# A change to a kernel

A Trainium2 kernel in Tile for eight cores. Each change is traced through the code before it is run; then its result is given, and at the end why.

## The inputs

From the reference program:

~~~python
kernel_name = 'mk_audio_tower_d1_tok_audfeat1024_r4_675259'
~~~

The reference program's inputs, by name, type and shape, before any split over the cores:

~~~text
x: bfloat16 [8, 750, 256]
L0_tok_W: bfloat16 [256, 768]
L0_tok_b: bfloat16 [256]
L0_attn_Wk: bfloat16 [256, 256]
L0_attn_Wq: bfloat16 [256, 256]
L0_attn_Wv: bfloat16 [256, 256]
L0_attn_Wp: bfloat16 [256, 256]
L0_attn_bp: bfloat16 [256]
L0_ffn_w1: bfloat16 [4, 256, 1024]
L0_ffn_b1: bfloat16 [4, 1024]
L0_ffn_w2: bfloat16 [4, 1024, 256]
L0_ffn_b2: bfloat16 [4, 256]
L0_ffn_wr: bfloat16 [256, 4]
L0_ffn_br: bfloat16 [4]
~~~

## The kernel

This version passes the check below.

~~~python
import numpy as np
import ml_dtypes
import concourse.bass as bass
import concourse.tile as tile
from concourse import mybir
from concourse.libnrt import PhysicalAddress, get_dma_mask_from_physical, logical_to_physical_core_id
BF = mybir.dt.bfloat16
F32 = mybir.dt.float32
ACT = mybir.ActivationFunctionType
ALU = mybir.AluOpType
AX = mybir.AxisListType
ENG = mybir.EngineType
T = 744
TS = [128, 128, 128, 128, 128, 104]
Q0 = [0, 384]
QN = [384, 360]
EXP_SET = "natural_log_exp_and_others"
GELU_SET = "gelu_and_others"
def input_shard_spec():
    return {"x": (("core_a", "core_b", "hbm"), None, None)}
def _consts():
    ident = np.eye(128, dtype=np.float32)
    mix = np.zeros((3, 128, 128), np.float32)
    onesp = np.zeros((3, 128, 128), np.float32)
    for k in range(3):
        for a in range(4):
            for b in range(4):
                if a != b:
                    mix[k, 32 * a, 32 * b + k] = 1.0
        for b in range(4):
            onesp[k, 0:4, 32 * b + k] = 1.0
    row0 = np.zeros((128, 128), np.float32)
    row0[0, :] = 1.0
    return np.concatenate([ident, row0, *mix, *onesp], axis=1).astype(ml_dtypes.bfloat16)
def _cf():
    p = np.arange(128)
    even = ((p % 32) < 16).astype(np.float32)
    tri = np.zeros((4, 4), np.float32)
    for e in range(4):
        for j in range(e):
            tri[e, j] = 1.0
    eps = np.full((128, 1), 1e-5, np.float32)
    hm = (p[:, None] // 16 == np.arange(8)[None, :]).astype(np.float32)
    return np.concatenate(
        [even[:, None], 1 - even[:, None], np.tile(tri.reshape(1, 16), (128, 1)), eps, hm], axis=1
    ).astype(np.float32)
def kernel(tc, ins, outs):
    nc = tc.nc
    out = outs[0]
    x = ins["x"]
    V, S, G, PE = nc.vector, nc.scalar, nc.gpsimd, nc.tensor
    cdram = nc.inline_tensor(_consts(), name="kconst_bf")
    cfdram = nc.inline_tensor(_cf(), name="kconst_f")
    with (
        tc.sbuf_pool(name="per", bufs=1) as per,
        tc.sbuf_pool(name="work", bufs=2) as work,
        tc.sbuf_pool(name="slow", bufs=1) as slow,
        tc.psum_pool(name="psS", bufs=2) as psS,
        tc.psum_pool(name="psO", bufs=1) as psO,
        tc.psum_pool(name="psM", bufs=1) as psM,
        tc.psum_pool(name="psF", bufs=2) as psF,
    ):
        cb = per.tile([128, 8, 128], BF, name="cb")
        cf = per.tile([128, 27], F32, name="cf")
        xs = per.tile([128, 6, 256], BF, name="xs")
        tw = per.tile([128, 2, 768], BF, name="tw")
        aw = per.tile([128, 4, 2, 256], BF, name="aw")
        w1 = [per.tile([128, 2, 1024], BF, name=f"w1_{e}") for e in range(4)]
        w2 = [per.tile([128, 8, 256], BF, name=f"w2_{e}") for e in range(4)]
        b1r = per.tile([32, 128], BF, name="b1r")
        b2r = per.tile([4, 256], BF, name="b2r")
        wr = per.tile([128, 2, 4], BF, name="wr")
        bb = per.tile([128, 2, 256], BF, name="bb")
        bbc = per.tile([128, 256], BF, name="bbc")
        bpb = per.tile([128, 256], BF, name="bpb")
        brb = per.tile([128, 4], BF, name="brb")
        xT = [per.tile([128, 2, 512], BF, name="xTa"), per.tile([128, 2, 384], BF, name="xTb")]
        twT = per.tile([128, 6, 256], BF, name="twT")
        awT = [per.tile([128, 2, 256], BF, name=f"awT{i}") for i in range(4)]
        h = [per.tile([128, 256], F32, name=f"h{i}") for i in range(6)]
        h2 = [per.tile([128, 256], F32, name=f"hr{i}") for i in range(6)]
        lgs = [per.tile([128, 3, 4], F32, name=f"lgs{i}") for i in range(2)]
        sels = [per.tile([128, 3, 4], F32, name=f"sels{i}") for i in range(2)]
        anchor = [per.tile([128, 1], F32, name=f"anc{i}") for i in range(2)]
        hn = [per.tile([128, 3, 256], BF, name=f"hn{i}") for i in range(2)]
        hnT = [per.tile([128, 2, 384], BF, name=f"hnT{i}") for i in range(2)]
        qT = [per.tile([128, 2, 384], BF, name=f"qT{i}") for i in range(2)]
        kM = [per.tile([128, 2, 8, 384], BF, name=f"kM{i}") for i in range(2)]
        v1 = [per.tile([128, 3, 16, 17], BF, name=f"v1_{i}") for i in range(2)]
        b1c = per.tile([128, 32], F32, name="b1c")
        gpad = per.tile([128, 32], BF, name="gpad")
        cg = per.tile([128, 256], BF, name="cg")
        dmat = per.tile([128, 3, 256], BF, name="dmat")
        y = [per.tile([128, 3, 256], BF, name=f"y{i}") for i in range(2)]
        yT = [per.tile([128, 2, 384], BF, name=f"yT{i}") for i in range(2)]
        xnT = [per.tile([128, 2, 384], BF, name=f"xnT{i}") for i in range(2)]
        gt = [per.tile([128, 3, 4], F32, name=f"gt{i}") for i in range(2)]
        gp = [per.tile([128, 4, 32], BF, name=f"gp{i}") for i in range(2)]
        ot = [per.tile([128, 3, 256], BF, name=f"ot{i}") for i in range(2)]
        hT = [[per.tile([128, 8, 384], BF, name=f"hT{e}")] for e in range(4)]
        rcs = [per.tile([128, 2, 3, 8, 1], F32, name=f"rc{i}") for i in range(2)]
        flag = [per.tile([1, 1], mybir.dt.int32, name=f"flag{i}") for i in range(2)]
        Pt = [per.tile([128, 2, 384], BF, name=f"P{i}") for i in range(8)]
        pcount = [0]
        every = per.tile([128, 7, 6, 256], BF, name="every")
        warm = per.tile([128, 512], BF, name="warm")
        V.memset(warm[:], 0.0)
        nc.sync.dma_start(xs[:, 0:2, :], x[0, 0:256, :].rearrange("(t p) d -> p t d", p=128))
        nc.scalar.dma_start(cb[:, 0:2, :], cdram[:, 0:256].rearrange("p (k c) -> p k c", c=128))
        nc.sync.dma_start(xs[:, 2:4, :], x[0, 256:512, :].rearrange("(t p) d -> p t d", p=128))
        nc.scalar.dma_start(tw[:], ins["L0_tok_W"][:, :].rearrange("(c p) d -> p c d", p=128))
        nc.scalar.dma_start(b1r[:], ins["L0_ffn_b1"][:, :].rearrange("e (m p) -> (e m) p", p=128))
        for i, n in ((0, "Wq"), (1, "Wk"), (2, "Wv"), (3, "Wp")):
            nc.sync.dma_start(aw[:, i, :, :], ins["L0_attn_" + n][:, :].rearrange("(c p) d -> p c d", p=128))
        V.memset(bb[:], 0.0)
        G.dma_start(cf[:], cfdram[:, :])
        nc.sync.dma_start(bb[0:1, 0, :], ins["L0_tok_b"][:].unsqueeze(0))
        nc.sync.dma_start(xs[:, 4, :], x[0, 512:640, :])
        nc.sync.dma_start(xs[0:110, 5, :], x[0, 640:750, :])
        nc.sync.dma_start(bb[0:1, 1, :], ins["L0_attn_bp"][:].unsqueeze(0))
        nc.sync.dma_start(bbc[:], ins["L0_tok_b"][:].unsqueeze(0).broadcast_to([128, 256]))
        nc.sync.dma_start(wr[:], ins["L0_ffn_wr"][:, :].rearrange("(c p) e -> p c e", p=128))
        nc.sync.dma_start(brb[:], ins["L0_ffn_br"][:].unsqueeze(0).broadcast_to([128, 4]))
        for e in range(4):
            nc.sync.dma_start(w1[e][:], ins["L0_ffn_w1"][e, :, :].rearrange("(c p) h -> p c h", p=128))
        nc.sync.dma_start(bpb[:], ins["L0_attn_bp"][:].unsqueeze(0).broadcast_to([128, 256]))
        nc.sync.dma_start(b2r[:], ins["L0_ffn_b2"][:, :])
        nc.sync.dma_start(cb[:, 2:8, :], cdram[:, 256:1024].rearrange("p (k c) -> p k c", c=128))
        for e in range(4):
            nc.sync.dma_start(w2[e][:], ins["L0_ffn_w2"][e, :, :].rearrange("(m p) d -> p m d", p=128))
        ident = cb[:, 0, :]
        row0 = cb[:, 1, :]
        onesc = per.tile([128, 1], BF, name="onesc")
        V.memset(onesc[:], 1.0)
        V.memset(v1[0][:, :, :, 16:17], 1.0)
        V.memset(v1[1][:, :, :, 16:17], 1.0)
        for P in Pt:
            G.memset(P[:, :, 232:384], 0.0)
        G.memset(gp[0][:], 0.0)
        G.memset(gp[1][:], 0.0)
        G.memset(ot[1][:, 2, :], 0.0)
        V.memset(rcs[0][:], 1.0)
        V.memset(rcs[1][:], 1.0)
        nhalf = per.tile([128, 3], F32, name="nhalf")
        V.memset(nhalf[:], -0.5)
        man = tc.manual_schedule(engines={ENG.Activation})
        man.__enter__()
        S.preload_act_table_set(GELU_SET)
        def big(dt=F32, n=512):
            return psS.tile([128, 2, n], dt, name="S", tag="S")
        def misc(shape, dt=F32):
            return psM.tile(shape, dt, name="m", tag="m")
        def fbank(shape, dt=F32):
            return psF.tile(shape, dt, name="f", tag="f")
        def obank(shape, dt=F32):
            return psO.tile(shape, dt, name="po", tag="po")
        def xpose_x(g):
            tl = range(0, 4) if g == 0 else range(4, 6)
            if g == 0:
                for c in range(2):
                    p = fbank([128, 512], BF)
                    for k, i in enumerate(tl):
                        PE.transpose(p[:, k * 128:k * 128 + 128], xs[:, i, c * 128:(c + 1) * 128], ident)
                    (V.tensor_copy if c == 0 else S.copy)(xT[0][:, c, :], p[:])
                V.tensor_copy(xT[1][:, :, 0:128], xT[0][:, :, 384:512])
                return
            p = misc([128, 2, 256], BF)
            for c in range(2):
                for k, i in enumerate(tl):
                    n = 128 if i < 5 else 110
                    PE.transpose(p[:, c, k * 128:k * 128 + n], xs[0:n, i, c * 128:(c + 1) * 128], ident[0:n, 0:n])
            V.tensor_copy(xT[1][:, :, 128:366], p[:, :, 0:238])
        def xpose_tw():
            for o in range(2):
                p = misc([128, 768], BF) if o == 0 else obank([128, 768], BF)
                for k in range(6):
                    PE.transpose(p[:, k * 128:(k + 1) * 128], tw[:, o, k * 128:(k + 1) * 128], ident)
                pv = p[:].rearrange("p (k o) -> p k o", k=6)
                if o == 0:
                    V.tensor_copy(twT[:, :, 0:128], pv)
                else:
                    S.copy(twT[:, 0:3, 128:256], pv[:, 0:3, :])
                    S.copy(twT[:, 3:6, 128:256], pv[:, 3:6, :])
        def xpose_aw(w, dve):
            p = big(BF, 1024)
            for m in range(2):
                for o in range(2):
                    for c in range(2):
                        PE.transpose(p[:, m, (c * 2 + o) * 128:(c * 2 + o + 1) * 128], aw[:, w + m, o, c * 128:(c + 1) * 128], ident)
            for m in range(2):
                (V.tensor_copy if dve else S.copy)(awT[w + m][:].rearrange("p c q -> p (c q)"), p[:, m, 0:512])
        lnw = {}
        def conv_tile(hf, k):
            if k == 0:
                lnw[hf] = (work.tile([128, 3, 6], F32, name="st"), work.tile([128, 3, 2], F32, name="mv"))
                if hf == 1:
                    V.memset(lnw[hf][1][:], 1.0)
            st, mv = lnw[hf]
            n = TS[3 * hf + k]
            hk = h[3 * hf + k]
            if (hf, k) in ((0, 2), (1, 0)):
                p = big()[:, 0, 0:256]
            else:
                p = fbank([128, 256])
            pk = p[0:n, :]
            if hf == 0:
                PE.matmul(pk, row0[:, 0:n], bb[:, 0, :], start=True, stop=False)
            for j in range(3):
                for c in range(2):
                    t0 = k * 128 + 3 * j
                    PE.matmul(pk, xT[hf][:, c, t0:t0 + n], twT[:, j * 2 + c, :], start=(hf == 1 and j == 0 and c == 0), stop=(j == 2 and c == 1))
            if hf == 0:
                V.bn_stats(st[0:n, k, :], pk)
                V.bn_aggr(mv[0:n, k, :], st[0:n, k, :])
                if k == 2:
                    ln1_rs(0)
                S.copy(hk[0:n, :], pk)
            else:
                V.tensor_tensor(hk[0:n, :], pk, bbc[0:n, :], op=ALU.add)
                V.bn_stats(st[0:n, k, :], hk[0:n, :])
                V.bn_aggr(mv[0:n, k, :], st[0:n, k, :])
        def ln1_rs(hf):
            mv = lnw[hf][1]
            rs = work.tile([128, 3], F32, name="rs")
            S.activation(rs[:], mv[:, :, 1], ACT.Ln, bias=cf[:, 18:19])
            S.activation(rs[:], rs[:], ACT.Exp, scale=-0.5)
            lnw[hf] = lnw[hf] + (rs,)
        def ln1(hf):
            if hf == 1:
                ln1_rs(hf)
            st, mv, rs = lnw[hf]
            for k in range(3):
                n = TS[3 * hf + k]
                V.tensor_scalar(hn[hf][0:n, k, :], h[3 * hf + k][0:n, :], mv[0:n, k, 0:1], rs[0:n, k:k + 1], op0=ALU.subtract, op1=ALU.mult)
        def xpose(dst, src, hf, psum):
            for c in range(2):
                for k in range(3):
                    n = TS[3 * hf + k]
                    PE.transpose(psum[:, c, k * 128:k * 128 + n], src[0:n, k, c * 128:(c + 1) * 128], ident[0:n, 0:n])
            V.tensor_copy(dst[:, :, 0:QN[hf]], psum[:, :, 0:QN[hf]])
        def qk(hf, hg):
            n = QN[hf]
            for w in (1, 0):
                p = fbank([128, 384])
                for c in range(2):
                    PE.matmul(p[:, 0:n], awT[w][:, c, hg * 128:(hg + 1) * 128], hnT[hf][:, c, 0:n], start=(c == 0), stop=(c == 1))
                if w == 0:
                    if hf == 0 and hg == 0:
                        S.copy(qT[hf][:, hg, 0:n], p[:, 0:n])
                    else:
                        V.tensor_copy(qT[hf][:, hg, 0:n], p[:, 0:n])
                else:
                    kk = work.tile([128, 384], BF, name="kk")
                    V.tensor_copy(kk[:, 0:n], p[:, 0:n])
                    for hl in range(8):
                        V.tensor_scalar(kM[hf][:, hg, hl, 0:n], kk[:, 0:n], cf[:, 19 + hl:20 + hl], None, op0=ALU.mult)
        def vproj(hf):
            for k in range(3):
                n = TS[3 * hf + k]
                p = fbank([128, 256])
                for c in range(2):
                    PE.matmul(p[0:n, :], hnT[hf][:, c, k * 128:k * 128 + n], awT[2][:, c, :], start=(c == 0), stop=(c == 1))
                V.tensor_copy(v1[hf][0:n, k, :, 0:16], p[0:n, :].rearrange("p (h d) -> p h d", h=16))
        UNITS = [
            [[(0, 0, 384)], [(1, 128, 256), (2, 256, 128)]],
            [[(0, 0, 360)], [(1, 0, 360)], [(2, 0, 360)], [(3, 0, 360)], [(4, 128, 232), (5, 256, 104)]],
        ]
        po_t = {}
        po_new = set()
        def unit_qk(hf, hg, pr, u):
            st = big()
            for a in range(2):
                off = 0
                for (kt, qo, n) in UNITS[hf][u]:
                    kn = TS[kt]
                    PE.matmul(
                        st[0:kn, a, off:off + n],
                        kM[kt // 3][:, hg, 2 * pr + a, (kt % 3) * 128:(kt % 3) * 128 + kn],
                        qT[hf][:, hg, qo:qo + n],
                        start=True, stop=True, skip_group_check=True,
                    )
                    off += n
            return st
        def unit_exp(hf, u, st, P):
            off = 0
            for (kt, qo, n) in UNITS[hf][u]:
                kn = TS[kt]
                S.activation(P[0:kn, :, off:off + n], st[0:kn, :, off:off + n], ACT.Exp, scale=0.25)
                if kt >= 3 * hf:
                    G.affine_select(
                        P[0:kn, :, off:off + kn], P[0:kn, :, off:off + kn],
                        pattern=[[0, 2], [1, kn]], compare_op=ALU.is_ge, fill=0.0, base=0, channel_multiplier=-1,
                    )
                off += n
        def av(hf, hg, pr, u, P):
            if (hf, hg) not in po_t:
                po_t[hf, hg] = psO.tile([128, 3, 136], F32, name="po", tag="po")
                po_new.add((hf, hg))
            po = po_t[hf, hg]
            for a in range(2):
                hl = 2 * pr + a
                off = 0
                for (kt, qo, nn) in UNITS[hf][u]:
                    kn = TS[kt]
                    for qt in range(qo // 128, 3):
                        g = hf * 3 + qt
                        c0 = off + qt * 128 - qo
                        PE.matmul(
                            po[:, qt, hl * 17:hl * 17 + 17],
                            P[0:kn, a, c0:c0 + 128],
                            v1[kt // 3][0:kn, kt % 3, hg * 8 + hl, :],
                            start=(hf, hg) in po_new, stop=(kt == g), skip_group_check=True,
                        )
                        po_new.discard((hf, hg))
                    off += nn
        def norm(hf, hg):
            po = po_t[hf, hg]
            pv = po[:].rearrange("p t (h d) -> p t h d", d=17)
            rc = rcs[hf][:, hg]
            for (a, b, n) in ([(0, 3, 128)] if hf == 0 else [(0, 2, 128), (2, 3, 104)]):
                V.reciprocal(rc[0:n, a:b], pv[0:n, a:b, :, 16:17])
                V.tensor_tensor(
                    y[hf][0:n, a:b, hg * 128:(hg + 1) * 128].rearrange("p t (h d) -> p t h d", d=16),
                    pv[0:n, a:b, :, 0:16], rc[0:n, a:b].broadcast_to([n, b - a, 8, 16]), op=ALU.mult)
        def check(hf):
            r = rcs[hf][:].rearrange("p a b c d -> p (a b c d)")
            mm = work.tile([128, 2], F32, name="mm")
            ok = work.tile([128, 2], F32, name="ok")
            bad = work.tile([128, 1], BF, name="bad")
            V.tensor_reduce(mm[:, 0:1], r, axis=AX.X, op=ALU.max)
            V.tensor_reduce(mm[:, 1:2], r, axis=AX.X, op=ALU.min)
            V.tensor_scalar(ok[:, 0:1], mm[:, 0:1], 1e20, None, op0=ALU.is_le)
            V.tensor_scalar(ok[:, 1:2], mm[:, 1:2], 1e-30, ok[:, 0:1], op0=ALU.is_ge, op1=ALU.mult)
            V.tensor_scalar(bad[:], ok[:, 1:2], -1.0, 1.0, op0=ALU.mult, op1=ALU.add)
            pf = misc([1, 1])
            PE.matmul(pf[:], bad[:], onesc[:], start=True, stop=True)
            V.tensor_copy(flag[hf][:], pf[:])
        def safe_attention(hf):
            wk = [min(384, T - 384 * b) for b in range(hf + 1)]
            with tc.For_i(0, 8, 1) as hl:
                for hg in range(2):
                    for qt in range(3):
                        g = 3 * hf + qt
                        n = TS[g]
                        st = big()
                        for b in range(hf + 1):
                            w = min(wk[b], 128 * (g + 1) - 384 * b)
                            PE.matmul(st[0:n, b, 0:w], qT[hf][:, hg, qt * 128:qt * 128 + n],
                                      kM[b][:, hg, bass.ds(hl, 1), 0:w].rearrange("p h t -> p (h t)"), start=True, stop=True)
                        nk = min(T, 128 * (g + 1))
                        sc = slow.tile([128, 768], F32, name="sc")
                        for b in range(hf + 1):
                            w = min(wk[b], nk - 384 * b)
                            V.tensor_copy(sc[0:n, 384 * b:384 * b + w], st[0:n, b, 0:w])
                        G.affine_select(sc[0:n, 128 * g:128 * g + n], sc[0:n, 128 * g:128 * g + n], pattern=[[-1, n]],
                                        compare_op=ALU.is_ge, fill=-3e38, base=0, channel_multiplier=1)
                        mx = work.tile([128, 1], F32, name="mx")
                        V.tensor_reduce(mx[0:n], sc[0:n, 0:nk], axis=AX.X, op=ALU.max)
                        V.tensor_scalar(sc[0:n, 0:nk], sc[0:n, 0:nk], mx[0:n], None, op0=ALU.subtract)
                        pq = slow.tile([128, 768], BF, name="pq")
                        S.activation(pq[0:n, 0:nk], sc[0:n, 0:nk], ACT.Exp, scale=0.25)
                        pt = psS.tile([128, 8, 128], BF, name="S", tag="S")
                        for kt in range(g + 1):
                            kn = TS[kt]
                            PE.transpose(pt[0:kn, kt, 0:n], pq[0:n, 128 * kt:128 * kt + kn], ident[0:n, 0:n])
                        ptb = slow.tile([128, 6, 128], BF, name="ptb")
                        if g == 5:
                            V.tensor_copy(ptb[:, 0:5, 0:n], pt[:, 0:5, 0:n])
                            V.tensor_copy(ptb[0:104, 5, 0:n], pt[0:104, 5, 0:n])
                        else:
                            V.tensor_copy(ptb[:, 0:g + 1, 0:n], pt[:, 0:g + 1, 0:n])
                        po = misc([128, 17])
                        for kt in range(g + 1):
                            kn = TS[kt]
                            PE.matmul(po[0:n, :], ptb[0:kn, kt, 0:n], v1[kt // 3][0:kn, kt % 3, bass.ds(hl + 8 * hg, 1), :].rearrange("p h d -> p (h d)"), start=(kt == 0), stop=(kt == g))
                        rq = work.tile([128, 1], F32, name="rq")
                        V.reciprocal(rq[0:n], po[0:n, 16:17])
                        V.tensor_scalar(y[hf][0:n, qt, bass.ds(hl * 16 + 128 * hg, 16)], po[0:n, 0:16], rq[0:n], None, op0=ALU.mult)
        def guard(hf):
            nonlocal man
            man.__exit__(None, None, None)
            rv = nc.values_load(flag[hf][:], min_val=0, max_val=128)
            with tc.If(rv != 0, preferred_fallthrough_block=False):
                S.preload_act_table_set(EXP_SET)
                safe_attention(hf)
                S.preload_act_table_set(GELU_SET)
                for c in range(2):
                    y_xpose(hf, c)
                mv, rs = proj(hf)
                xn = ln2(hf, mv, rs)
                xn_xpose(hf, xn)
            man = tc.manual_schedule(engines={ENG.Activation})
            man.__enter__()
            S.copy(anchor[hf][:], xnT[hf][:, 0, 0:1])
        def y_xpose(hf, c):
            pt = misc([128, 384], BF)
            for k in range(3):
                n = TS[3 * hf + k]
                PE.transpose(pt[:, k * 128:k * 128 + n], y[hf][0:n, k, c * 128:(c + 1) * 128], ident[0:n, 0:n])
            V.tensor_copy(yT[hf][:, c, 0:QN[hf]], pt[:, 0:QN[hf]])
        def proj(hf):
            st = work.tile([128, 3, 6], F32, name="st")
            mv = work.tile([128, 3, 2], F32, name="mv")
            rs = work.tile([128, 3], F32, name="rs")
            if hf == 1:
                V.memset(mv[:], 1.0)
            for k in range(3):
                i = 3 * hf + k
                n = TS[i]
                p = ((obank, misc, fbank)[k] if hf == 1 else fbank)([128, 256])[0:n, :]
                if hf == 0:
                    PE.matmul(p, row0[:, 0:n], bb[:, 1, :], start=True, stop=False, skip_group_check=True)
                for c in range(2):
                    PE.matmul(p, yT[hf][:, c, k * 128:k * 128 + n], awT[3][:, c, :], start=(hf == 1 and c == 0), stop=(c == 1), skip_group_check=True)
                V.tensor_tensor(h2[i][0:n, :], p, h[i][0:n, :], op=ALU.add)
                V.bn_stats(st[0:n, k, :], h2[i][0:n, :])
                V.bn_aggr(mv[0:n, k, :], st[0:n, k, :])
            return mv, rs
        def ln2(hf, mv, rs):
            G.tensor_scalar(rs[:], mv[:, :, 1], 1e-5, None, op0=ALU.add)
            G.tensor_tensor(rs[:], rs[:], nhalf[:], op=ALU.pow)
            xn = work.tile([128, 3, 256], BF, name="xn")
            for k in range(3):
                i = 3 * hf + k
                n = TS[i]
                V.tensor_scalar(xn[0:n, k, :], h2[i][0:n, :], mv[0:n, k, 0:1], rs[0:n, k:k + 1], op0=ALU.subtract, op1=ALU.mult)
            return xn
        def xn_xpose(hf, xn):
            pt = misc([128, 2, 384], BF)
            xpose(xnT[hf], xn, hf, pt)
        def router(hf):
            lg, sel = lgs[hf], sels[hf]
            if hf == 1:
                V.memset(lg[:], 0.0)
            pl = misc([128, 3, 4])
            for k in range(3):
                n = TS[3 * hf + k]
                for c in range(2):
                    PE.matmul(pl[0:n, k, :], xnT[hf][:, c, k * 128:k * 128 + n], wr[:, c, :], start=(c == 0), stop=(c == 1))
            for (a, b, n) in ([(0, 3, 128)] if hf == 0 else [(0, 2, 128), (2, 3, 104)]):
                V.tensor_tensor(lg[0:n, a:b, :], pl[0:n, a:b, :], brb[0:n].unsqueeze(1).broadcast_to([n, b - a, 4]), op=ALU.add)
            cmp = work.tile([128, 3, 4, 4], F32, name="cmp")
            eq = work.tile([128, 3, 4, 4], F32, name="eq")
            sm = work.tile([128, 3, 1], F32, name="sm")
            sl_ = work.tile([128, 3, 4], F32, name="sl_")
            lj = lg[:].unsqueeze(2).broadcast_to([128, 3, 4, 4])
            le = lg[:].unsqueeze(3).broadcast_to([128, 3, 4, 4])
            tri = cf[:, 2:18].rearrange("p (a b) -> p a b", a=4).unsqueeze(1).broadcast_to([128, 3, 4, 4])
            V.tensor_tensor(cmp[:], lj, le, op=ALU.is_gt)
            V.tensor_tensor(eq[:], lj, le, op=ALU.is_equal)
            V.tensor_tensor(eq[:], eq[:], tri, op=ALU.mult)
            V.tensor_tensor(cmp[:], cmp[:], eq[:], op=ALU.add)
            V.tensor_reduce(sel[:], cmp[:], axis=AX.X, op=ALU.add)
            V.tensor_scalar(sel[:], sel[:], 1.5, None, op0=ALU.is_lt)
            V.tensor_tensor(sl_[:], sel[:], lg[:], op=ALU.mult)
            V.tensor_reduce(sm[:], sl_[:], axis=AX.X, op=ALU.add)
            V.scalar_tensor_tensor(lg[:], lg[:], 2.0, sm[:].broadcast_to([128, 3, 4]), op0=ALU.mult, op1=ALU.subtract)
        def gates(hf):
            sel = sels[hf]
            th = work.tile([128, 3, 4], F32, name="th")
            S.activation(th[:], lgs[hf][:], ACT.Tanh, scale=0.5)
            V.tensor_scalar(th[:], th[:], 0.5, 0.5, op0=ALU.mult, op1=ALU.add)
            V.tensor_tensor(gt[hf][:], th[:], sel[:], op=ALU.mult)
            V.tensor_copy(gp[hf][:, :, 0:3], gt[hf][:].rearrange("p t e -> p e t"))
        def base(hf):
            p = misc([128, 128], BF)
            PE.transpose(p[:], gp[hf][:].rearrange("p a b -> p (a b)"), ident)
            gT = work.tile([128, 128], BF, name="gT")
            V.tensor_copy(gT[:], p[:])
            for k in range(3):
                n = TS[3 * hf + k]
                p2 = misc([128, 256])
                PE.matmul(p2[:], gT[:], dmat[:, k, :], start=True, stop=True)
                V.tensor_tensor(h2[3 * hf + k][0:n, :], p2[0:n, :], h2[3 * hf + k][0:n, :], op=ALU.add)
        def expert_consts(a, b):
            if a == 0:
                st["pc"] = misc([128, 256])
                PE.matmul(st["pc"][:], warm[:, 0:128], warm[:, 0:256], start=True, stop=False, skip_group_check=True)
            pc = st["pc"]
            for m in range(a, b):
                for e in range(4):
                    PE.matmul(pc[32 * e:32 * e + 1, :], gpad[:, e * 8 + m:e * 8 + m + 1], w2[e][:, m, :], start=False, stop=(m == 7), tile_position=(0, 32 * e), skip_group_check=True)
            if b == 8:
                V.tensor_copy(cg[:], pc[:])
        def dmats():
            for k in range(3):
                pd = misc([128, 256])
                PE.matmul(pd[:], cb[:, 2 + k, :], cg[:], start=True, stop=False)
                PE.matmul(pd[:], cb[0:4, 5 + k, :], b2r[:], start=False, stop=True)
                V.tensor_copy(dmat[:, k, :], pd[:])
        def b1prep():
            pb = misc([128, 32], BF)
            PE.transpose(pb[:], b1r[:], ident[0:32, 0:32])
            V.tensor_copy(b1c[:], pb[:])
        def ffn1(hf, e, mp):
            qn = QN[hf]
            p = big()
            for a in range(2):
                m = 2 * mp + a
                for c in range(2):
                    PE.matmul(p[:, a, 0:qn], w1[e][:, c, m * 128:(m + 1) * 128], xnT[hf][:, c, 0:qn], start=(c == 0), stop=(c == 1))
            for a in range(2):
                m = 2 * mp + a
                S.activation(hT[e][0][:, m, 0:qn], p[:, a, 0:qn], ACT.Gelu, bias=b1c[:, e * 8 + m:e * 8 + m + 1])
        def ffn2_mm(hf, e, k, bank):
            n = TS[3 * hf + k]
            p = bank([128, 256])
            for m in range(8):
                PE.matmul(p[0:n, :], hT[e][0][:, m, k * 128:k * 128 + n], w2[e][:, m, :], start=(m == 0), stop=(m == 7))
            return p
        def ffn2_add(hf, e, k, p):
            i = 3 * hf + k
            n = TS[i]
            o = h2[i][0:n, :] if e < 3 else ot[hf][0:n, k, :]
            V.scalar_tensor_tensor(o, p[0:n, :], gt[hf][0:n, k, e:e + 1], h2[i][0:n, :], op0=ALU.mult, op1=ALU.add)
        def ffn2(hf, e, k):
            ffn2_add(hf, e, k, ffn2_mm(hf, e, k, fbank))
        pw = fbank([128, 512])
        for _ in range(7):
            PE.matmul(pw[:], warm[:, 0:128], warm[:], start=True, stop=True)
        xpose_x(0)
        xpose_tw()
        xpose_aw(0, True)
        b1prep()
        S.activation(gpad[:], b1c[:], ACT.Gelu)
        S.preload_act_table_set(EXP_SET)
        conv_tile(0, 0)
        xpose_x(1)
        conv_tile(0, 1)
        conv_tile(0, 2)
        ln1(0)
        xpose_aw(2, False)
        conv_tile(1, 0)
        for c in range(2):
            p = misc([128, 384], BF) if c == 0 else obank([128, 384], BF)
            for k in range(3):
                PE.transpose(p[:, k * 128:k * 128 + 128], hn[0][:, k, c * 128:(c + 1) * 128], ident)
            (V.tensor_copy if c == 0 else S.copy)(hnT[0][:, c, :], p[:])
        qk(0, 0)
        fillers = []
        def fill(n=1):
            for _ in range(n):
                if fillers:
                    fillers.pop(0)()
        pend = []
        def flush(keep=0):
            while len(pend) > keep:
                for f in pend.pop(0):
                    f()
        def block(hf, hg, d):
            return [(hf, hg, d, u) for u in range(len(UNITS[hf]))]
        def attn(seq):
            def scores(v):
                hf, hg, d, u = v
                return [unit_qk(hf, hg, pr, u) for pr in (2 * d, 2 * d + 1)]
            sts = scores(seq[0])
            for i, (hf, hg, d, u) in enumerate(seq):
                prs = (2 * d, 2 * d + 1)
                Ps = [Pt[(pcount[0] + k) % 8] for k in range(2)]
                pcount[0] += 2
                for st, P in zip(sts, Ps):
                    unit_exp(hf, u, st, P)
                if i + 1 < len(seq):
                    sts = scores(seq[i + 1])
                flush(1)
                fill(1)
                todo = []
                pend.append(todo)
                for pr, P in zip(prs, Ps):
                    todo.append(lambda hf=hf, hg=hg, pr=pr, P=P, u=u: av(hf, hg, pr, u, P))
                if d == 1 and u == len(UNITS[hf]) - 1:
                    todo.append(lambda hf=hf, hg=hg: norm(hf, hg))
                    todo.append(lambda hf=hf, hg=hg: y_xpose(hf, hg))
                    if (hf, hg) == (0, 1):
                        todo.append(lambda hf=hf: check(hf))
        fillers += [lambda: (vproj(0), conv_tile(1, 1)), lambda: (qk(0, 1), conv_tile(1, 2)), lambda: None, lambda: None, lambda: (ln1(1), xpose(hnT[1], hn[1], 1, misc([128, 2, 384], BF))),
                    lambda: qk(1, 0), lambda: vproj(1)]
        st = {}
        def f_proj(hf):
            st["mv"] = proj(hf)
        def f_ln2(hf):
            st["xn"] = ln2(hf, *st["mv"])
            if hf == 1:
                xn_xpose(hf, st["xn"])
        fillers += [lambda: None, lambda: qk(1, 1), lambda: f_proj(0), lambda: expert_consts(0, 4), lambda: (f_ln2(0), expert_consts(4, 8)), lambda: None, lambda: None, lambda: None, lambda: xn_xpose(0, st['xn'])]
        d1 = block(1, 0, 1)
        attn(block(0, 0, 0) + block(0, 0, 1) + block(0, 1, 0) + block(0, 1, 1) + block(1, 0, 0) + d1[:3])
        S.preload_act_table_set(GELU_SET)
        guard(0)
        for k in range(3):
            n = TS[3 + k]
            V.tensor_tensor(h[3 + k][0:n, :], h[3 + k][0:n, :], bpb[0:n, :], op=ALU.add)
        for mp in range(4):
            ffn1(0, 0, mp)
        router(0)
        gates(0)
        for e in range(1, 3):
            for mp in range(4):
                ffn1(0, e, mp)
            if e == 1:
                dmats()
                base(0)
        S.preload_act_table_set(EXP_SET)
        fillers += [lambda: None] * 2
        fillers += [lambda e=e, k=k: ffn2(0, e, k) for e in range(3) for k in range(3)]
        attn(d1[3:] + block(1, 1, 0) + block(1, 1, 1))
        flush()
        f_proj(1)
        check(1)
        f_ln2(1)
        S.preload_act_table_set(GELU_SET)
        for mp in range(4):
            ffn1(0, 3, mp)
        fill(99)
        pl = [ffn2_mm(0, 3, k, (fbank, fbank, obank)[k]) for k in range(3)]
        guard(1)
        for k in range(3):
            ffn2_add(0, 3, k, pl[k])
        for mp in range(4):
            ffn1(1, 0, mp)
        router(1)
        gates(1)
        base(1)
        for e in range(1, 4):
            for mp in range(4):
                ffn1(1, e, mp)
                if e < 3 and mp < 3:
                    ffn2(1, e - 1, mp)
                if e == 3 and mp in (1, 3):
                    ffn2(1, 2, mp // 2)
        ffn2(1, 3, 0)
        ffn2(1, 3, 1)
        ffn2(1, 2, 2)
        ffn2(1, 3, 2)
        man.__exit__(None, None, None)
        parts = [(0, 0, 3), (1, 0, 1), (1, 1, 2), (1, 2, 3)]
        def root_of(arm):
            base = arm.logical - arm.logical % 8
            return logical_to_physical_core_id(base, arm.node_id_4, trn_type="TRN2")
        with tc.collective(replica_groups=[list(range(8))], shared_outs=[every[:]], sems=len(parts)) as cc:
            for arm in tc.SwitchCoreId([ENG.Pool, ENG.SP, ENG.Activation], n=512):
                rank = arm.logical % 8
                dst = root_of(arm)
                if rank != 0:
                    pa = PhysicalAddress.from_phys(dst, node_id=arm.node_id_4)
                    mask = get_dma_mask_from_physical(arm.pa.phys, dst)
                    for i, (hf, a, b) in enumerate(parts):
                        cc.remote_dma(
                            every[:, rank - 1, 3 * hf + a:3 * hf + b, :].rearrange("p t d -> p (t d)"),
                            ot[hf][:, a:b, :].rearrange("p t d -> p (t d)"),
                            remote_sem=cc.sems[i], pid=pa.pnc, routing_id=pa.rid, dma_engine_mask=mask)
                else:
                    cc.wait_entry_barrier(synchronizes=[every[:]])
                    total = sum(
                        get_dma_mask_from_physical(
                            logical_to_physical_core_id(arm.logical + r, arm.node_id_4, trn_type="TRN2"), dst).bit_count()
                        for r in range(1, 8))
                    for i, (hf, a, b) in enumerate(parts):
                        for t in range(a, b):
                            g = 3 * hf + t
                            n = TS[g]
                            nc.scalar.dma_start(out[0, g * 128:g * 128 + n, :], ot[hf][0:n, t, :])
                        cc.wait_inc(cc.sems[i], total, acquire=[every[:, :, 3 * hf + a:3 * hf + b, :]])
                        for t in range(a, b):
                            g = 3 * hf + t
                            n = TS[g]
                            nc.sync.dma_start(out[1:8, g * 128:g * 128 + n, :].rearrange("r p d -> p r d"), every[0:n, :, g, :])
~~~

## The check

Each version is built for the chip and then run in the instruction-level simulator with its race detector on. The run must end, and the outputs must be finite and agree with the reference within bounds. A version can fail by a data race, a semaphore race, a deadlock, NaN or inf, wrong values, a read of memory that it has not written, or a refusal by the build. The simulator fills memory that was never written with NaN and refuses most reads of bytes that still belong to an earlier tile. Tile gives a tile its slot at its first write; tiles of one tag take their slots in the order in which the code first writes them, while other ready work may be reordered; a deadlock over slots is found when the kernel is built.

## Change 1, to the kernel above

~~~diff
--- before.py
+++ after.py
@@ -391,7 +391,10 @@
                 xn_xpose(hf, xn)
             man = tc.manual_schedule(engines={ENG.Activation})
             man.__enter__()
-            S.copy(anchor[hf][:], xnT[hf][:, 0, 0:1])
+            if hf == 0:
+                S.copy(anchor[hf][:], xnT[hf][:, 0, 0:1])
+            else:
+                S.copy(ot[0][:, :, 0], xnT[hf][:, 0, 0:3])
         def y_xpose(hf, c):
             pt = misc([128, 384], BF)
             for k in range(3):
~~~

### Trace

1. The diff has one hunk, at the end of `guard`.
   - For hf = 0 the line `S.copy(anchor[hf][:], xnT[hf][:, 0, 0:1])` stays.
   - For hf = 1 it becomes `S.copy(ot[0][:, :, 0], xnT[hf][:, 0, 0:3])`, which touches column 0 of `ot[0]` and three columns of `xnT[1]`.
   - `anchor[1]` loses its only access. No pool tag, PSUM tile or semaphore is named.

2. Is the operand legal? `ot[0]` is [128, 3, 256] BF, so `ot[0][:, :, 0]` is [128, 3] with a step of 256 elements. `xnT[1][:, 0, 0:3]` is [128, 3]. Both are bf16 in SBUF and dim 0 is the partition, so the SBUF page of the Trainium skill has no objection. ScalarE reads and writes SBUF. The operand is legal.

3. Are the source bytes written? `f_ln2(1)` runs `xn_xpose(hf, st["xn"])`, which fills `xnT[1][:, :, 0:360]` before `guard(1)`, and the `tc.If` body may rewrite it. Columns 0 to 2 hold data either way. `anchor[1]` is never read, so no read is orphaned.

4. Do wrong values reach the output? After `guard(1)`, `ffn2_add(0, 3, k, pl[k])` takes `o = ot[hf][0:n, k, :]` with n = TS[k] = 128 for k = 0, 1, 2. All 256 columns of each row k are rewritten, column 0 included. Tile tracks this write after write, so the add lands last and the collective reads good data. The values would be right if the kernel runs.

5. What does that ordering cost? All three `ffn2_add(0, 3, k)` now have to follow the new copy, since each k holds one of the three strided elements. The copy reads `xnT[1]`, which the `tc.If(rv != 0 ...)` body writes through `xn_xpose(hf, xn)`, so it has to follow the whole conditional. It is also on Activation, whose order is manual again after the If. So: If, then copy, then the three adds.

6. Which slots do those adds release? `pl = [ffn2_mm(0, 3, k, (fbank, fbank, obank)[k]) for k in range(3)]` stands just before `guard(1)`.
   - `pl[0]` and `pl[1]` take both slots of tag "f" (`psF`, bufs=2).
   - `pl[2]` takes the single slot of tag "po" (`psO`, bufs=1).
   - Each tile's only reader is its `ffn2_add`, so its slot is free only after that add.

7. What does the If of `guard(1)` need? Its body calls `proj(hf)` with hf = 1, and there `((obank, misc, fbank)[k] if hf == 1 else fbank)([128, 256])`.
   - Trip k = 0 first writes a "po" tile.
   - Trip k = 1 writes an "m" tile.
   - Trip k = 2 writes an "f" tile.

   The "po" tile of trip 0 comes after `pl[2]` in the order of its tag, so it needs `pl[2]`'s slot, and psO has no second one. Trip 2 needs a slot that `pl[0]` or `pl[1]` holds.

8. How does the code before the change get that slot? There `ffn2_add(0, 3, k)` is VectorE work outside the manual order. It reads `pl[k]`, `gt[0]` and `h2[0..2]`, and writes `ot[0]`. The body for hf = 1 touches `h2[3..5]`, `y[1]`, `yT[1]` and `xnT[1]`, none of them shared. The adds are ready once the hT[3] matmuls end, so they may be placed ahead of the conditional, which frees "po" and "f". The old copy wrote `anchor[1]`, which the adds never touch.

9. Can the adds still be placed ahead of the conditional? By step 5 they wait on the copy, the copy waits on the If, and by step 7 the If waits on a slot that only the adds free. The ring is: If → `pl[2]`'s slot → `ffn2_add(0, 3, 2)` → copy to `ot[0]` → If. The conditional is scheduled as one unit, so nothing outside can run halfway through it. The flag's runtime value does not matter, because the slots are settled at build.

10. Does `guard(0)` show the same ring? Its branch still writes `anchor[0]`, and no later instruction waits on that. It closes.

11. The operand, source and value checks close. The ring of step 9 does not depend on timing: every edge is a data dependency or a single-slot pool. The forecast is that the build finds a deadlock over the "po" slot at the conditional of `guard(1)`, before anything is simulated.

Verdict before the run: it deadlocks (chance of passing: 5 in 100).

### Result

The version deadlocked.

~~~text
concourse.bass_interp.DeadlockException: Deadlock detected!
Tile po_2077 (needed by I-1860, BassTileConditionalBlock from kernel.py::383) is waiting for a slot of tag 'po' (without tag= or offset=, a tile's tag is its name) of pool 'psO' (bufs=1); all of that tag's slots are held by po_1836.
If the tiles on a line above must be live at the same time, raise bufs= for their tag or give some of them another tag.
Core 0, ins I-2111, InstTensorCopy from kernel.py::397 deadlocked waiting for instruction I-2108, InstTensorCopy from kernel.py::240 to complete in instruction I-2111
Core 0, ins I-2112, InstTensorScalarPtr from kernel.py::518 deadlocked waiting for instruction I-2111, InstTensorCopy from kernel.py::397 to complete in instruction I-2112
Core 0, ins I-2113, InstTensorScalarPtr from kernel.py::518 deadlocked waiting for instruction I-2111, InstTensorCopy from kernel.py::397 to complete in instruction I-2113
Core 0, ins I-2116, InstMatmult from kernel.py::504 deadlocked waiting for instruction I-2108, InstTensorCopy from kernel.py::240 to complete in instruction I-2116
Core 0, ins I-2116, InstMatmult from kernel.py::504 deadlocked waiting for instruction I-2043, InstMatmult from kernel.py::365 to start in instruction I-2116
Core 0, ins I-2117, InstMatmult from kernel.py::504 deadlocked waiting for instruction I-2108, InstTensorCopy from kernel.py::240 to complete in instruction I-2117
Core 0, ins I-2117, InstMatmult from kernel.py::504 deadlocked waiting for instruction I-2116, InstMatmult from kernel.py::504 to start in instruction I-2117
Core 0, ins I-2117, InstMatmult from kernel.py::504 deadlocked waiting for instruction I-2043, InstMatmult from kernel.py::365 to start in instruction I-2117
Core 0, ins I-2118, InstMatmult from kernel.py::504 deadlocked wa
~~~

## Trying a fix

Step 9 found this ring: po_2077 of the conditional at line 383 waits for po_1836, `pl[2]`, while the adds I-2112 and I-2113 wait for copy I-2111. The repair must stop `pl` holding slots across `guard(1)` and keep the copy ahead of the adds.

~~~diff
--- before.py
+++ after.py
@@ -616,6 +616,6 @@
             ffn1(0, 3, mp)
         fill(99)
+        guard(1)
         pl = [ffn2_mm(0, 3, k, (fbank, fbank, obank)[k]) for k in range(3)]
-        guard(1)
         for k in range(3):
             ffn2_add(0, 3, k, pl[k])
~~~

The conditional now writes its "po" and "f" tiles before `pl`. The earlier holders of those slots are read by `f_proj(1)` and the fillers, which never touch `ot[0]`, so the conditional can be placed. The copy, the matmuls and the adds follow. `hT[3]` keeps its data until `ffn1(1, 3, mp)`, and the adds overwrite column 0. The slot counts do not change. The remaining risk is a second ring with the fixed Activation order, and none is visible. Chance of passing: 93 in 100.

The patched version passed the check.

The pass confirms the cure: the "po" ring is gone while the copy to `ot[0]` still precedes the adds. It does not test the "f" conflict by itself, and the patched version was not run on a chip. Given up is the placing of the 24 `pl` matmuls ahead of the conditional. "The repair must stop `pl` holding slots across `guard(1)`" is too narrow: the branch's `proj` could take only "m" tiles instead.

## Why change 1 failed

The deciding rule comes from the message and the code: a conditional is placed as one unit and needs a slot of each tag that its body allocates, and `psO` has `bufs=1`. A tile whose release waits for something written in the conditional cannot hold that slot. Before the change the copy wrote `anchor[1]`, which no add touches, so the adds could precede the conditional and free "po".

On a chip. The build stops while the instructions are being ordered, so no program exists and nothing reaches a chip.

The trace in hindsight. The decisive step is 9, resting on 6 and 7, which name the "po" slot the message then prints. Step 8 names what had protected the same lines before.

Step 10 is false in "no later instruction waits on that": nothing reads `anchor[0]`, but the manual Activation order that step 5 itself states puts the Gelus of `ffn1(0, 0, mp)` behind that copy. Its conclusion stands: the slots those Gelus free are of tag "S", which the branch of `guard(0)` also uses, but they belong to tiles first written after the branch's own, so the branch does not wait for them.

The second slot conflict, on "f" at trip 2 of `proj(1)`, follows from the code: `pl[0]` and `pl[1]` hold both slots. The printed part of the message names only "po". The patched version has neither, as all three `pl` tiles are now first written after the branch's own. Steps 2 to 4 on operand, source and values are consistent with its pass.

To carry over. When an edit makes the readers of live PSUM tiles wait for something written in a Tile conditional, list the tags that the conditional's body allocates and check that none of them needs a slot those tiles hold.
